# Finer-grained hand-overs around the token transposes, the second FFN product and the output store, with the next chunk's first attention steps issued earlier

A Trainium2 kernel in raw Bass, reviewed for correctness before it was run.

## The reference

~~~python
import numpy as np
import jax
import jax.numpy as jnp
def _softmax(x, axis=-1):
    return jax.nn.softmax(x, axis=axis)
def _gelu(x):
    return jax.nn.gelu(x, approximate=True)
def _silu(x):
    return jax.nn.silu(x)
def _sigmoid(x):
    return jax.nn.sigmoid(x)
def _layernorm(x, axis=-1, eps=1e-05):
    m = jnp.mean(x, axis=axis, keepdims=True)
    v = jnp.var(x, axis=axis, keepdims=True)
    return (x - m) / jnp.sqrt(v + eps)
def _scatter_add(tgt, idx, src, axis=0):
    return tgt.at[idx].add(src)
def _segment_sum(src, seg, n):
    return jax.ops.segment_sum(src, seg, n)
kernel_name = 'mk_vit_tower_cls_d1_tok_img1024_r4_96278c'
def setup_inputs(seed: int=0):
    np.random.seed(seed)
    _w = jnp.asarray
    def _rec_inputs():
        import jax
        import jax.numpy as jnp
        _rk = jax.random.key(seed)
        x = -0.00016672 + 0.999947 * jax.random.normal(jax.random.fold_in(_rk, 1), (64, 3, 96, 96), jnp.float32)
        cls_tok = 0.02 * jax.random.normal(jax.random.fold_in(_rk, 5), (1, 1, 256), jnp.float32)
        return (x, cls_tok)
    x, cls_tok = _rec_inputs()
    def _L0_tok_setup():
        import jax, jax.numpy as jnp
        import numpy as np
        B, C, H, W = (64, 3, 96, 96)
        P = 16
        HP, WP = (H // P, W // P)
        N = HP * WP
        F = C * P * P
        D = 256
        key = jax.random.key(seed)
        k1, k2, k3, k4, k5 = jax.random.split(key, 5)
        data = jax.random.normal(k1, (B, C, H, W), dtype=jnp.float32)
        lim = 1.0 / np.sqrt(F)
        W_lin = jax.random.uniform(k2, (D, F), minval=-lim, maxval=lim, dtype=jnp.float32)
        b_lin = jax.random.uniform(k3, (D,), minval=-lim, maxval=lim, dtype=jnp.float32)
        class_token = jax.random.normal(k4, (1, 1, D), dtype=jnp.float32)
        position_embeddings = jax.random.normal(k5, (1, N + 1, D), dtype=jnp.float32)
        return {'data': data, 'W_lin': W_lin, 'b_lin': b_lin, 'class_token': class_token, 'position_embeddings': position_embeddings}
    _L0_tok_all = _L0_tok_setup()
    _L0_tok_in = {k: v for k, v in _L0_tok_all.items() if k in ('W_lin', 'b_lin', 'class_token', 'position_embeddings')}
    del _L0_tok_all
    def _L0_attn_setup():
        import jax, jax.numpy as jnp
        import numpy as np
        FOCUS = 3
        EPS = 1e-06
        def _norm_last(t):
            return t / jnp.sum(t, axis=-1, keepdims=True)
        key = jax.random.key(seed)
        ks = jax.random.split(key, 6)
        B, N, C = (4, 1024, 256)
        s = 0.02
        return {'x': jax.random.normal(ks[0], (B, N, C), jnp.float32), 'w_qkv': jax.random.normal(ks[1], (3 * C, C), jnp.float32) * s, 'w_proj': jax.random.normal(ks[2], (C, C), jnp.float32) * s, 'b_proj': jax.random.normal(ks[3], (C,), jnp.float32) * s, 'w_dwc': jax.random.normal(ks[4], (C, 3), jnp.float32) * s, 'b_dwc': jax.random.normal(ks[5], (C,), jnp.float32) * s}
    _L0_attn_all = _L0_attn_setup()
    _L0_attn_in = {k: v for k, v in _L0_attn_all.items() if k in ('w_qkv', 'w_proj', 'b_proj', 'w_dwc', 'b_dwc')}
    del _L0_attn_all
    def _L0_ffn_setup():
        import jax, jax.numpy as jnp
        import numpy as np
        TEMPERATURE = 0.5
        CAPACITY_FACTOR = 1.25
        TOP_K = 1
        key = jax.random.key(seed)
        ks = jax.random.split(key, 5)
        B, S, D, H, E = (4, 512, 256, 512, 8)
        s = 0.02
        return {'x': jax.random.normal(ks[0], (B, S, D), jnp.float32), 'gate_w': jax.random.normal(ks[1], (E, D), jnp.float32) * s, 'gate_b': jnp.zeros((E,), jnp.float32), 'rms_w': jnp.ones((E,), jnp.float32), 'w1': jax.random.normal(ks[2], (E, D, H), jnp.float32) * s, 'b1': jnp.zeros((E, H), jnp.float32), 'w2': jax.random.normal(ks[3], (E, H, D), jnp.float32) * s, 'b2': jnp.zeros((E, D), jnp.float32)}
    _L0_ffn_all = _L0_ffn_setup()
    _L0_ffn_in = {k: v for k, v in _L0_ffn_all.items() if k in ('gate_w', 'gate_b', 'rms_w', 'w1', 'b1', 'w2', 'b2')}
    del _L0_ffn_all
    return {'x': x, 'cls_tok': cls_tok, 'L0_tok_W_lin': _L0_tok_in['W_lin'], 'L0_tok_b_lin': _L0_tok_in['b_lin'], 'L0_tok_class_token': _L0_tok_in['class_token'], 'L0_tok_position_embeddings': _L0_tok_in['position_embeddings'], 'L0_attn_w_qkv': _L0_attn_in['w_qkv'], 'L0_attn_w_proj': _L0_attn_in['w_proj'], 'L0_attn_b_proj': _L0_attn_in['b_proj'], 'L0_attn_w_dwc': _L0_attn_in['w_dwc'], 'L0_attn_b_dwc': _L0_attn_in['b_dwc'], 'L0_ffn_gate_w': _L0_ffn_in['gate_w'], 'L0_ffn_gate_b': _L0_ffn_in['gate_b'], 'L0_ffn_rms_w': _L0_ffn_in['rms_w'], 'L0_ffn_w1': _L0_ffn_in['w1'], 'L0_ffn_b1': _L0_ffn_in['b1'], 'L0_ffn_w2': _L0_ffn_in['w2'], 'L0_ffn_b2': _L0_ffn_in['b2']}
def reference(x, cls_tok, L0_tok_W_lin, L0_tok_b_lin, L0_tok_class_token, L0_tok_position_embeddings, L0_attn_w_qkv, L0_attn_w_proj, L0_attn_b_proj, L0_attn_w_dwc, L0_attn_b_dwc, L0_ffn_gate_w, L0_ffn_gate_b, L0_ffn_rms_w, L0_ffn_w1, L0_ffn_b1, L0_ffn_w2, L0_ffn_b2):
    import jax
    import jax.numpy as jnp
    def _L0_tok_ref(data, W_lin, b_lin, class_token, position_embeddings):
        import jax, jax.numpy as jnp
        import numpy as np
        B, C, H, W = (64, 3, 96, 96)
        P = 16
        HP, WP = (H // P, W // P)
        N = HP * WP
        F = C * P * P
        D = 256
        b = data.shape[0]
        x = data.reshape(b, C, HP, P, WP, P)
        x = x.transpose(0, 2, 4, 1, 3, 5).reshape(b, N, F)
        x = jnp.einsum('bnf,df->bnd', x, W_lin) + b_lin
        cls = jnp.broadcast_to(class_token, (b, 1, D))
        out = jnp.concatenate([cls, x], axis=1) + position_embeddings
        return out
    def _L0_attn_ref(x, w_qkv, w_proj, b_proj, w_dwc, b_dwc):
        import jax, jax.numpy as jnp
        import numpy as np
        FOCUS = 3
        EPS = 1e-06
        def _norm_last(t):
            return t / jnp.sum(t, axis=-1, keepdims=True)
        B, N, C = x.shape
        H = 16
        d = C // H
        qkv = jnp.einsum('bnc,oc->bno', x, w_qkv).reshape(B, N, 3, H, d)
        qkv = jnp.transpose(qkv, (2, 0, 3, 1, 4))
        q, k, v = (qkv[0], qkv[1], qkv[2])
        q = _norm_last(jax.nn.relu(q) + EPS)
        k = _norm_last(jax.nn.relu(k) + EPS)
        q = _norm_last(q ** FOCUS)
        k = _norm_last(k ** FOCUS)
        kv = jnp.einsum('bhnd,bhne->bhde', k, v)
        z = 1.0 / (jnp.einsum('bhnd,bhd->bhn', q, k.sum(axis=2)) + EPS)
        out = jnp.einsum('bhnd,bhde,bhn->bhne', q, kv, z)
        out = jnp.transpose(out, (0, 2, 1, 3)).reshape(B, N, C)
        xp = jnp.pad(out, ((0, 0), (1, 1), (0, 0)))
        conv = xp[:, 0:N, :] * w_dwc[:, 0] + xp[:, 1:N + 1, :] * w_dwc[:, 1] + xp[:, 2:N + 2, :] * w_dwc[:, 2] + b_dwc
        out = out + conv
        return jnp.einsum('bnc,oc->bno', out, w_proj) + b_proj
    def _L0_ffn_ref(x, gate_w, gate_b, rms_w, w1, b1, w2, b2):
        import jax, jax.numpy as jnp
        import numpy as np
        TEMPERATURE = 0.5
        CAPACITY_FACTOR = 1.25
        TOP_K = 1
        B, S, D = x.shape
        E = gate_w.shape[0]
        xf = x.reshape(-1, D)
        N = xf.shape[0]
        logits = xf @ gate_w.T + gate_b
        eps = jnp.finfo(logits.dtype).eps
        ms = jnp.mean(logits * logits, axis=-1, keepdims=True)
        logits = logits * jax.lax.rsqrt(ms + eps) * rms_w
        gates = jax.nn.softmax(logits / TEMPERATURE, axis=-1)
        g, idx = jax.lax.top_k(gates, TOP_K)
        g, idx = (g[:, 0], idx[:, 0])
        capacity = min(int(np.ceil(N * TOP_K / E * CAPACITY_FACTOR)), N)
        counts = jnp.zeros((E,), jnp.int32).at[idx].add(1)
        active = (counts > 0) & (capacity >= 1)
        mask = active[idx].astype(gates.dtype)
        masked = g * mask
        norm_g = masked / (masked + 1e-06)
        h = jax.nn.gelu(jnp.einsum('nd,edh->neh', xf, w1) + b1, approximate=False)
        y = jnp.einsum('neh,ehd->ned', h, w2) + b2
        out = (y * norm_g[:, None, None]).sum(axis=1)
        return out.reshape(B, S, D)
    h = _L0_tok_ref(x, L0_tok_W_lin, L0_tok_b_lin, L0_tok_class_token, L0_tok_position_embeddings)
    h = jnp.concatenate([jnp.broadcast_to(cls_tok, (h.shape[0], 1, h.shape[2])), h], axis=1)
    h = h + _L0_attn_ref(_layernorm(h, axis=-1), L0_attn_w_qkv, L0_attn_w_proj, L0_attn_b_proj, L0_attn_w_dwc, L0_attn_b_dwc)
    h = h + _L0_ffn_ref(_layernorm(h, axis=-1), L0_ffn_gate_w, L0_ffn_gate_b, L0_ffn_rms_w, L0_ffn_w1, L0_ffn_b1, L0_ffn_w2, L0_ffn_b2)
    return h
_drawn_inputs = setup_inputs
def setup_inputs(seed=0):
    import zlib
    import numpy as np
    out = dict(_drawn_inputs(seed))
    spreads = {'L0_ffn_gate_b': (0.0, 2.0),
     'L0_ffn_rms_w': (1.0, 0.6),
     'L0_ffn_b1': (0.0, 0.1),
     'L0_ffn_b2': (0.0, 0.1)}
    factors = {'L0_tok_b_lin': 3.157,
     'L0_attn_b_proj': 2.768,
     'L0_attn_w_dwc': 57.012,
     'L0_attn_b_dwc': 6.87,
     'L0_ffn_gate_w': 64.0,
     'cls_tok': 3.844}
    for name, (base, spread) in spreads.items():
        noise = np.random.default_rng([zlib.crc32(name.encode()), seed]).standard_normal(out[name].shape)
        drawn = base * np.exp(spread * noise) if base else spread * noise
        out[name] = jnp.asarray(drawn.astype(out[name].dtype))
    for name, factor in factors.items():
        out[name] = (out[name] * factor).astype(out[name].dtype)
    return out
~~~

## The kernel before

This version passed the check below.

Parts that the change does not touch are left out, as marked.

~~~python
from contextlib import ExitStack
import concourse.bass as bass
from concourse import mybir
F32 = mybir.dt.float32
F32R = mybir.dt.float32r
ALU = mybir.AluOpType
ACT = mybir.ActivationFunctionType
AX = mybir.AxisListType.X
IMAGES, CHAN, SIDE, PATCH = 64, 3, 96, 16
GRID = SIDE // PATCH
PATCHES = GRID * GRID
SEQ = PATCHES + 2
D = 256
KT = D // 128
PIX = CHAN * PATCH * PATCH
PKT = PIX // 128
HEADS, HD = 16, 16
EXPERTS, HID = 8, 512
MT = EXPERTS * HID // 128
ATT_PIECES = 4
PIECES = ATT_PIECES + MT
CHUNKS = 8
IMG = IMAGES // CHUNKS
TOK = IMG * SEQ
PTOK = IMG * PATCHES
TI = 3
TT = TI * SEQ
TILE0 = [0, 3, 5]
NT = len(TILE0)
HPK = 128 // HD
KVW = TI * 128 + TI
DUP = 128
KVE = 2 * NT * KT
NUMW = 128 + HPK
ATT_EPS = 1e-6
LN_EPS = 1e-5
RMS_EPS = 1.1920928955078125e-07
GATE_SCALE = 2.0
NORM_EPS = 1e-6
GBUF = 2
SBUF_G = 4
LAG = 3
LATE = (4, 6, 16, 17, 18, 19, 22, 26, 31)
FIRST_PARTS = [range(0, 1), range(1, 3), range(3, PKT)]
LOADS = (4, 4, 4, 8, 16)
KEEP_CLOCK = {0: 1, 4: 9, 22: 4, 26: 8, 31: 8}
SPLIT_X = {27: (0,), 28: (1, 2), 29: (3, 4), 30: (5,)}
POOL_ATT = 2
FIRST_LO = MT // 2
SPLIT_HI = {0: 2, 1: 2, 4: 4, 11: 4, 15: 4, 18: 4, 24: 6, 26: 6}
def load_of(m):
    return next(i for i in range(len(LOADS)) if m < sum(LOADS[:i + 1]))
def kv_bank(j):
    return (1, 0, 2, 1, 0, 3)[j]
def spread(q, t):
    ap = q[:, :, t, :]
    (pitch, parts), (k_step, k_n), _ = ap.ap
    return bass.AP(ap.tensor, ap.offset, [[pitch, parts], [k_step, k_n], [TT + SEQ, TI], [1, SEQ]])
def vit_block(nc, x_p, w_lin, gate_w, w_pieces, vecs, b1, rows, consts, out):
    with ExitStack() as ctx:
        def sb(name, shape, dt=F32):
            return ctx.enter_context(nc.sbuf_tensor(name, shape, dt))
        def under(name, shape, dt=F32):
            with nc.sbuf_tensor(name, shape, dt) as t:
                return t
        def sem(name):
            return ctx.enter_context(nc.semaphore(name))
# ... lines 68 to 76 left out
        NV = SEQ - 1 + 1 + 1 + 1 + 3 + 1 + EXPERTS
        vec_sb = sb("vec_sb", [128, KT, NV])
        b1_sb = sb("b1_sb", [128, MT])
        row_sb = sb("row_sb", [TT, D + 2 * EXPERTS])
        con_sb = sb("con_sb", [128, 128 + 128 + HPK + TI])
# ... lines 82 to 99 left out
        neg_half = sb("neg_half", [TT, NT])
        feat_h = sb("feat_h", [128, KT, IMG, SEQ])
        tok_hb = sb("tok_hb", [TT, NT, D])
        tok_a = sb("tok_a", [TT, NT, D])
        feat_1 = sb("feat_1", [128, KT, TOK])
        feat_2 = sb("feat_2", [128, KT, TOK])
        x_hi = under("x_hi", [128, PKT, PTOK], F32R)
# ... lines 107 to 110 left out
        x2_lo = sb("x2_lo", [128, KT, TOK], F32R)
        g_hi = sb("g_hi", [128, SBUF_G, TOK], F32R)
        g_lo = sb("g_lo", [128, SBUF_G, TOK], F32R)
        q_spread = sb("q_spread", [128, KT, NT, TI * TT])
        tok_h2n = under("tok_h2n", [TT, NT, D])
# ... lines 116 to 132 left out
        ps_a = ctx.enter_context(nc.psum_tensor("ps_a", [128, 4, 512], F32))
        ps_h = ctx.enter_context(nc.psum_tensor("ps_h", [128, 2, 512], F32))
        ps_y = ctx.enter_context(nc.psum_tensor("ps_y", [128, KT, 512], F32))
        ps_tok01 = ps_a[0:TT, 0:2, :].rearrange("p b n -> p (b n)")[:, 0:NT * D].rearrange("p (t d) -> p t d", t=NT)
        ps_tok23 = ps_a[0:TT, 2:4, :].rearrange("p b n -> p (b n)")[:, 0:NT * D].rearrange("p (t d) -> p t d", t=NT)
        ps_feat01 = ps_a[:, 0:2, 0:TOK]
        ps_feat23 = ps_a[:, 2:4, 0:TOK]
# ... lines 140 to 157 left out
        patch_ps = sem("patch_ps")
        h_feat = sem("h_feat")
        h_tok = sem("h_tok")
        stat1 = sem("stat1")
        rstd1 = sem("rstd1")
# ... lines 163 to 186 left out
        c_mid = sem("c_mid")
        c_add = sem("c_add")
        c_hi = sem("c_hi")
        c_lo = sem("c_lo")
        proj_ps = sem("proj_ps")
        h2_ready = sem("h2_ready")
        stat2 = sem("stat2")
        rstd2 = sem("rstd2")
        xn2 = sem("xn2")
        x2_ps = sem("x2_ps")
        x2_f = sem("x2_f")
        logit_ps = sem("logit_ps")
        gate_v = sem("gate_v")
        gate_rms = sem("gate_rms")
        gate_t = sem("gate_t")
        x2_hi_ok = sem("x2_hi_ok")
        x2_lo_ok = sem("x2_lo_ok")
        h2_moved = sem("h2_moved")
        hid_ps = sem("hid_ps")
        gelu_ok = sem("gelu_ok")
        g_hi_ok = sem("g_hi_ok")
        g_lo_ok = sem("g_lo_ok")
        y_part = sem("y_part")
        y_feat = sem("y_feat")
        y_tok = sem("y_tok")
        out_sb = sem("out_sb")
        stored = sem("stored")
        GSTEPS = 15
        LSTEPS = NT + 7
        TABLES = KT + KT + 4 + 2 * KT
        feat_toks = [slice(SEQ * i, SEQ * i + TT) for i in TILE0]
        def load_lin(queue, h):
            ks = slice(FIRST_PARTS[h].start, FIRST_PARTS[h].stop)
            queue.dma_start(lin_raw[:, ks, :], w_lin[:, ks, :]).then_inc(ld_x0[h], 16)
        block = ctx.enter_context(nc.Block())
        @block.sync
        def _(sp):
            for h, ks in enumerate(FIRST_PARTS):
                sp.dma_start(x_raw[:, ks.start:ks.stop, :], x_p[0][:, ks.start:ks.stop, :]).then_inc(ld_x0[h], 16)
                if h > 0:
                    load_lin(sp, h)
            first = 0
            for i, n in enumerate(LOADS):
                if i == 1:
                    sp.dma_start(row_sb[:, :], rows).then_inc(ld_rows, 16)
                    sp.dma_start(b1_sb[:, :], b1).then_inc(ld_rows, 16)
                if i == 2:
                    sp.wait_ge(patch_ps, KT)
                    sp.dma_start(x_raw[:, :, :], x_p[1]).then_inc(ld_x, 16)
                sp.dma_start(w_raw[:, first:first + n, :], w_pieces[:, first:first + n, :]).then_inc(ld_w[i], 16)
                first += n
            sp.dma_start(gate_sb[:, :, :], gate_w).then_inc(ld_gate, 16)
            def load_next(c):
                sp.wait_ge(num_ps, (c + 1) * NT + NT)
                sp.dma_start(x_raw[:, :, :], x_p[c + 2]).then_inc(ld_x, 16)
            def store(c):
                sp.wait_ge(out_sb, c * NT + NT)
                sp.dma_start(out[c, 0:2 * TT, :].rearrange("(t p) d -> p t d", t=2),
                             tok_b[:, 0:2, :]).then_inc(stored, 16)
                sp.dma_start(out[c, 2 * TT:TOK, :], tok_b[3 * TT - TOK:TT, 2, :]).then_inc(stored, 16)
            with sp.Fori(0, CHUNKS - 2) as c:
                load_next(c)
                store(c)
            store(CHUNKS - 2)
            store(CHUNKS - 1)
            sp.wait_ge(stored, 32 * CHUNKS + 32)
        @block.tensor
        def _(pe):
            def patch_1(mt):
                if mt == 0:
                    pe.wait_ge(ld_x, 16)
                for k in range(PKT):
                    mm = pe.matmul(ps_h[:, mt, 0:PTOK], lin_raw[:, k, mt * 128:mt * 128 + 128],
                                   x_raw[:, k, :], start=(k == 0), stop=(k == PKT - 1))
                mm.then_inc(patch_ps, 1)
            def patch(p, mt):
                for k in range(PKT):
                    if mt == 0:
                        pe.wait_ge(x_lo_ok, (p - 2) * PKT + k + 1)
                    for n, (w, x) in enumerate(((lin_hi, x_hi), (lin_lo, x_hi), (lin_hi, x_lo))):
                        mm = pe.matmul(ps_a[:, mt, 0:PTOK], w[:, k, mt * 128:mt * 128 + 128], x[:, k, :],
                                       start=(k == 0 and n == 0), stop=(k == PKT - 1 and n == 2))
                mm.then_inc(patch_ps, 1)
            def to_tok(dst, src, done):
                for t in range(NT):
                    for k in range(KT):
                        mm = pe.transpose(dst[:, t, k * 128:k * 128 + 128], src[:, k, feat_toks[t]], ident)
                mm.then_inc(done, 1)
            def to_feat(a, dst, src, ready, per, done):
                for t in range(NT):
                    if t < per:
                        pe.wait_ge(ready, a * per + t + 1)
                    for k in range(KT):
                        mm = pe.transpose(dst[:, k, feat_toks[t]], src[:, t, k * 128:k * 128 + 128],
                                          ident[0:TT, 0:TT])
                mm.then_inc(done, 1)
            def kv_tiles(tiles):
                for t in tiles:
                    for k in range(KT):
                        for n, (x, w) in enumerate(((att_hi, qkv[0]), (att_hi, qkv[1]), (att_lo, qkv[0]))):
                            mm = pe.matmul(ps_a[0:TT, 1 + t, :], x[:, k, feat_toks[t]], w[:, k, D:3 * D],
                                           start=(k == 0 and n == 0), stop=(k == KT - 1 and n == 2))
                    mm.then_inc(kv_ps, 1)
            def q_features(mt):
                cols = slice(mt * 128, mt * 128 + 128)
                for k in range(KT):
                    for n, (w, x) in enumerate(((qkv[0], att_hi), (qkv[1], att_hi), (qkv[0], att_lo))):
                        mm = pe.matmul(ps_a[:, 0, 0:TOK], w[:, k, cols], x[:, k, :],
                                       start=(k == 0 and n == 0), stop=(k == KT - 1 and n == 2))
                mm.then_inc(q_ps, 1)
            def kv_product(a, j):
                t, k = j // KT, j % KT
                c0 = DUP if t == NT - 1 else 0
                if k == 0:
                    pe.wait_ge(v_ready, a * NT + t + 1)
                if j in (3, 4):
                    pe.wait_ge(kvp_sb, a * KVE + 2 * (j - 3) + 2)
                pe.matmul(ps_a[:, kv_bank(j), c0:KVW], tok_a[:, t, k * 128:k * 128 + 128],
                          v_masked[:, t % 2, k, c0:KVW], start=True, stop=True).then_inc(kvp_ps, 1)
            def numerators(a, t):
                pe.wait_ge(kvp_sb, a * KVE + (KVE if t == 2 else 2 * 4))
                for k in range(KT):
                    for i in range(TI):
                        kv = kv_sb[:, 1, k, TI - 1, :] if t == NT - 1 and i == 0 else kv_sb[:, t % 2, k, i, :]
                        mm = pe.matmul(ps_a[0:TT, 1 + t, k * 256:k * 256 + NUMW],
                                       q_spread[:, k, t, i * TT:i * TT + TT], kv, start=(i == 0), stop=(i == TI - 1))
                mm.then_inc(num_ps, 1)
            def attend(a, s):
                if s == 0:
                    pe.wait_ge(h_feat, a * KT + KT)
                    to_tok(ps_tok01, feat_h[:, :, :, :].rearrange("p k i s -> p k (i s)"), h_tok)
                if s == 4:
                    to_feat(a, ps_feat23, tok_a, xn1, NT, x1_ps)
                if s == 6:
                    pe.wait_ge(x1_lo, a * KT + KT)
                    pe.wait_ge(hb_ready, a + 1)
                    kv_tiles([0, 1])
                if s == 7:
                    kv_tiles([2])
                    q_features(0)
                if s == 10:
                    pe.wait_ge(q_relu, a * KT + 1)
                    q_features(1)
                if s == 14:
                    pe.wait_ge(k_norm, a + 1)
                    kv_product(a, 0)
                    pe.wait_ge(q_relu, a * KT + KT)
                    kv_product(a, 1)
                if s == 15:
                    kv_product(a, 2)
                if s == 16:
                    kv_product(a, 3)
                    kv_product(a, 4)
                    kv_product(a, 5)
# ... lines 341 to 349 left out
                if s == 26:
                    pe.wait_ge(c_lo, a * KT + KT)
                    for t in range(NT):
                        for k in range(KT):
                            for n, (x, w) in enumerate(((att_hi, proj[0]), (att_hi, proj[1]), (att_lo, proj[0]))):
                                mm = pe.matmul(ps_tok01[:, t, :], x[:, k, feat_toks[t]], w[:, k, :],
                                               start=(k == 0 and n == 0), stop=(k == KT - 1 and n == 2))
                        if t >= NT - 2:
                            mm.then_inc(proj_ps, 1)
                if s == 31:
                    to_feat(a, ps_feat23, tok_a, xn2, NT, x2_ps)
            def logits(a):
                pe.wait_ge(x2_f, a * KT + KT)
                for t in range(NT):
                    for k in range(KT):
                        mm = pe.matmul(ps_a[0:TT, 3, t * 128:t * 128 + 128], feat_2[:, k, feat_toks[t]],
                                       gate_sb[:, k, :], start=(k == 0), stop=(k == KT - 1))
                mm.then_inc(logit_ps, 1)
            def three_passes(dst, w_cols, m, hi, lo, first, last):
                for n, (w, x) in enumerate(((w_hi, hi), (w_lo, hi), (w_hi, lo))):
                    mm = pe.matmul(dst, w[:, ATT_PIECES + m, w_cols], x, start=(first and n == 0), stop=(last and n == 2))
                return mm
            def hidden(c, m):
                if m == 0:
                    pe.wait_ge(x2_lo_ok, c * KT + KT)
                if m in (0, FIRST_LO):
                    pe.wait_ge(w_lo_ok, FIRST_LO if m == 0 else MT)
                if m >= 2:
                    pe.wait_ge(gelu_ok, c * MT + m - 1)
                for k in range(KT):
                    mm = three_passes(ps_h[:, m % 2, 0:TOK], slice(k * 128, k * 128 + 128), m,
                                      x2_hi[:, k, :], x2_lo[:, k, :], k == 0, k == KT - 1)
                mm.then_inc(hid_ps, 1)
            def back(c, m):
                pe.wait_ge(g_lo_ok, c * MT + m + 1)
                for k in range(KT):
                    mm = three_passes(ps_y[:, k, 0:TOK], slice(256 + k * 128, 256 + k * 128 + 128), m,
                                      g_hi[:, m % SBUF_G, :], g_lo[:, m % SBUF_G, :], m == 0, m == MT - 1)
                mm.then_inc(y_part, 1)
            def body(c, with_attend, with_patch):
                for m in range(MT):
                    hidden(c, m)
                    if with_attend and m not in LATE:
                        attend(c + 1, m)
                    if m >= LAG:
                        back(c, m - LAG)
                    if with_attend and m in LATE:
                        attend(c + 1, m)
                if with_patch:
                    patch(c + 2, 0)
                for m in range(MT - LAG, MT):
                    back(c, m)
                if with_attend:
                    logits(c + 1)
                if with_patch:
                    patch(c + 2, 1)
                pe.wait_ge(y_feat, c * KT + KT)
                if with_attend:
                    pe.wait_ge(gate_v, (c + 1) * GSTEPS + 1)
                to_tok(ps_tok23, feat_1, y_tok)
            def keep_clock(n, src):
                for _ in range(n):
                    pe.matmul(ps_y[:, 0, 0:256], src[:, 0:128], src[:, 0:256], start=True, stop=True)
            pe.wait_ge(blank, 1)
            keep_clock(3, feat_1[:, 0, :])
            for h, ks in enumerate(FIRST_PARTS):
                pe.wait_ge(ld_x0[h], 32)
                for mt in range(KT):
                    for k in ks:
                        mm = pe.matmul(ps_a[:, mt, 0:PTOK], lin_raw[:, k, mt * 128:mt * 128 + 128],
                                       x_raw[:, k, :], start=(k == 0), stop=(k == PKT - 1))
                    if ks.stop == PKT:
                        mm.then_inc(patch_ps, 1)
            pe.wait_ge(table, TABLES)
            pe.wait_ge(zeroed, 1)
            pe.wait_ge(ld_small, 32)
            for s in range(MT):
                if s == 6:
                    pe.wait_ge(att_pool_ok, POOL_ATT)
                    pe.wait_ge(att_lo_ok, ATT_PIECES - POOL_ATT)
                if s in KEEP_CLOCK:
                    keep_clock(KEEP_CLOCK[s], con_sb)
                attend(0, s)
                if s == 4:
                    patch_1(0)
# ... lines 435 to 439 left out
            with pe.Fori(0, CHUNKS - 2) as c:
                body(c, True, True)
            body(CHUNKS - 2, True, False)
            body(CHUNKS - 1, False, False)
        @block.scalar
        def _(act):
            def attend(a, s, c=None):
                if s == 4:
                    act.wait_ge(x1_ps, a + 1)
                    for k in range(KT):
                        act.activation(att_hi[:, k, :], ps_feat23[:, k, :], ACT.Copy).then_inc(x1_hi, 1)
                for t in {7: (0, 1), 8: (2,)}.get(s, ()):
                    if c is not None and t == 0:
                        act.wait_ge(stored, 32 * c + 32)
                    act.wait_ge(k_relu, a * NT + t + 1)
                    act.activation(tok_b[:, t, :], tok_a[:, t, :], ACT.Square).then_inc(k_sq, 1)
                if s in (8, 10, 15):
                    t = {8: 0, 10: 1, 15: 2}[s]
                    if t == 2:
                        act.wait_ge(kvp_ps, a * NT * KT + KT)
                    for i in range(1 if t == NT - 1 else 0, TI):
                        v = act.activation(v_masked[:, t % 2, :, i * 128:i * 128 + 128],
                                           ps_a[0:TT, 1 + t, D:2 * D].rearrange("p (k e) -> p k e", k=KT),
                                           ACT.Copy, scale=img_mask[:, i:i + 1])
                    v.then_inc(v_ready, 1)
                if s == 11:
                    act.wait_ge(q_relu, a * KT + KT)
                    act.activation(feat_1[:, :, :], feat_2[:, :, :], ACT.Square).then_inc(q_sq, 1)
                if s == 22:
                    act.wait_ge(o_ps, a + 1)
                    for k in range(KT):
                        act.activation(feat_1[:, k, :], ps_a[:, 2 + k, 0:TOK], ACT.Identity,
                                       bias=b_dwc[:, k, :], scale=w_mid[:, k:k + 1]).then_inc(c_mid, 1)
                if s == 24:
                    for k in range(KT):
                        act.wait_ge(c_add, a * 2 * KT + 2 * k + 2)
                        act.activation(att_hi[:, k, :], feat_1[:, k, :], ACT.Copy).then_inc(c_hi, 1)
                if s == 31:
                    act.wait_ge(x2_ps, a + 1)
# ... lines 479 to 482 left out
                    act.wait_ge(h2_ready, 2 * c + 2)
                    act.activation(tok_h2c[:, :, :], tok_h2n[:, :, :], ACT.Copy).then_inc(h2_moved, 1)
                if s == 14:
                    act.wait_ge(gate_v, c * GSTEPS + 8)
                    act.activation(lg[:, 2, :, :], lg[:, 1, :, :], ACT.Tanh, scale=GATE_SCALE / 2).then_inc(gate_t, 1)
            def split_patches(c, s):
                if s == 27:
                    act.wait_ge(ld_x, 16 * c + 32)
                    act.wait_ge(proj_ps, 2 * c + 4)
                for k in SPLIT_X.get(s, ()):
                    act.activation(x_hi[:, k, :], x_raw[:, k, :], ACT.Copy).then_inc(x_hi_ok, 1)
            def body(c, with_attend, with_patch):
                for m in range(MT):
                    act.wait_ge(hid_ps, c * MT + m + 1)
                    if m >= GBUF:
                        act.wait_ge(g_lo_ok, c * MT + m - GBUF + 1)
                    act.activation(gel[:, m % GBUF, :], ps_h[:, m % 2, 0:TOK], ACT.Gelu,
                                   bias=b1_sb[:, m:m + 1]).then_inc(gelu_ok, 1)
                    current(c, m)
                    if with_attend:
                        attend(c + 1, m, c)
                    if with_patch:
                        split_patches(c, m)
                act.wait_ge(y_part, c * MT + MT)
                for k in range(KT):
                    act.activation(feat_1[:, k, :], ps_y[:, k, 0:TOK], ACT.Identity,
                                   bias=b2_sum[:, k:k + 1]).then_inc(y_feat, 1)
            load_lin(act, 0)
            act.dma_start(vec_sb[:, :, :], vecs).then_inc(ld_small, 16)
            act.dma_start(con_sb[:, :], consts).then_inc(ld_small, 16)
            def split_hi(m):
                act.wait_ge(ld_w[load_of(m)], 16)
                act.activation(w_hi[:, m, :], w_raw[:, m, :], ACT.Copy).then_inc(w_hi_ok, 1)
            act.wait_ge(ld_small, 32)
            act.wait_ge(table, TABLES)
            for m in range(ATT_PIECES):
                split_hi(m)
            m = ATT_PIECES
            act.wait_ge(ld_rows, 32)
            for s in range(MT):
                attend(0, s)
                for _ in range(SPLIT_HI.get(s, 0)):
                    split_hi(m)
                    m += 1
                if s == 20:
                    act.wait_ge(patch_ps, 2 * KT)
                    act.activation(lin_hi[:, :, :], lin_raw[:, :, :], ACT.Copy).then_inc(lin_hi_ok, 1)
            with act.Fori(0, CHUNKS - 2) as c:
                body(c, True, True)
            body(CHUNKS - 2, True, False)
            body(CHUNKS - 1, False, False)
        @block.vector
        def _(dve):
            def f32(ap):
                return ap.bitcast(F32)
            def half_stats(a, src, stat):
                for t in range(NT):
                    dve.bn_stats(stats[:, t, :], src[:, t, :]).then_inc(stat, 1)
            def layer_stats(a, stat):
                base = a * LSTEPS
# ... lines 543 to 551 left out
                dve.scalar_tensor_tensor(out=var_e[:, :], in0=ls[:, 3, :], scalar=0.25, in1=ls[:, 4, :],
                                         op0=ALU.mult, op1=ALU.add).then_inc(stat, 1)
            def normalise(a, src, done):
                for t in range(NT):
                    dve.tensor_scalar(tok_a[:, t, :], src[:, t, :], mean[:, t:t + 1], rstd[:, t:t + 1],
                                      ALU.subtract, ALU.mult).then_inc(done, 1)
            def kv_evacuate(a, j):
                t, k = j // KT, j % KT
                dve.wait_ge(kvp_ps, a * NT * KT + j + 1)
                first = 1 if t == NT - 1 else 0
                if j == 2 * KT:
                    dve.wait_ge(num_ps, a * NT + 1)
# ... lines 564 to 568 left out
                dve.scalar_tensor_tensor(out=kv_sb[:, t % 2, k, first:TI, 128:NUMW],
# ... lines 570 to 573 left out
                                         op0=ALU.add, op1=ALU.mult).then_inc(kvp_sb, 1)
            def attend(a, s, running=False):
                heads = lambda ap: ap.rearrange("p t (h e) -> p (t h) e", e=HD)
                if s == 0:
                    dve.wait_ge(h_tok, a + 1)
                    half_stats(a, ps_tok01, stat1)
                if s == 1:
                    layer_stats(a, stat1)
                if s == 2:
                    dve.wait_ge(rstd1, a + 1)
                    normalise(a, ps_tok01, xn1)
                if s == 3:
                    dve.tensor_tensor(tok_hb[:, :, :], ps_tok01,
                                      b_proj.unsqueeze(1).to_broadcast([TT, NT, D]), ALU.add).then_inc(hb_ready, 1)
                if s == 4:
# ... lines 589 to 600 left out
                if s == 8:
                    relu_q(0)
                if s == 11 and running:
                    dve.wait_ge(h2_moved, a)
                    dve.tensor_copy(v_masked[:, 0, :, TI * 128:KVW],
# ... lines 606 to 623 left out
                if s == 12:
                    dve.wait_ge(q_sq, a + 1)
                    for t in range(NT):
                        dve.tensor_tensor(spread(q_spread, t),
                                          feat_1[:, :, feat_toks[t]].rearrange("p k (i s) -> p k i s", i=TI),
                                          feat_2[:, :, feat_toks[t]].rearrange("p k (i s) -> p k i s", i=TI),
                                          ALU.mult).then_inc(q_cube, 1)
# ... lines 631 to 645 left out
                if s == 23:
                    o_img = ps_feat23.rearrange("p k (i s) -> p k i s", s=SEQ)
                    c_img = feat_1[:, :, :].rearrange("p k (i s) -> p k i s", s=SEQ)
                    for k in range(KT):
                        for side in range(2):
                            dst = c_img[:, k, :, 1:SEQ] if side == 0 else c_img[:, k, :, 0:SEQ - 1]
                            src = o_img[:, k, :, 0:SEQ - 1] if side == 0 else o_img[:, k, :, 1:SEQ]
                            if side == 0:
                                dve.wait_ge(c_mid, a * KT + k + 1)
                            else:
                                dve.wait_ge(c_add, a * 2 * KT + 2 * k + 1)
                            dve.scalar_tensor_tensor(out=dst, in0=src, scalar=dwc[:, k, 2 * side:2 * side + 1],
                                                     in1=dst, op0=ALU.mult, op1=ALU.add).then_inc(c_add, 1)
                if s == 24:
                    for k in range(KT):
                        dve.wait_ge(c_hi, a * KT + k + 1)
                        dve.tensor_tensor(att_lo[:, k, :], feat_1[:, k, :], f32(att_hi[:, k, :]),
                                          ALU.subtract).then_inc(c_lo, 1)
                if s == 27:
                    dve.wait_ge(hb_ready, a + 1)
                    for b, tiles in enumerate((slice(0, 2), slice(2, 3))):
                        dve.wait_ge(proj_ps, 2 * a + b + 1)
                        dve.tensor_tensor(tok_h2n[:, tiles, :], ps_tok01[:, tiles, :], tok_hb[:, tiles, :],
                                          ALU.add).then_inc(h2_ready, 1)
                    dve.wait_ge(h2_ready, 2 * a + 2)
# ... lines 671 to 715 left out
                dve.tensor_reduce(gs[:, 4, :], lg[:, 1, :, :], AX, ALU.add).then_inc(gate_v, 1)
                dve.wait_ge(gate_v, a * GSTEPS + 13)
                dve.tensor_scalar(gs[:, 5, :], gs[:, 4, :], NORM_EPS, 1.0, ALU.mult, ALU.add).then_inc(gate_v, 1)
                dve.wait_ge(gate_v, a * GSTEPS + 14)
                dve.reciprocal(gate_n[:, :], gs[:, 5, :]).then_inc(gate_v, 1)
            def split_input(a, running):
                if running:
                    dve.wait_ge(hid_ps, a * MT)
                for k in range(KT):
                    dve.wait_ge(x2_f, a * KT + k + 1)
                    dve.tensor_copy(x2_hi[:, k, :], feat_2[:, k, :]).then_inc(x2_hi_ok, 1)
                    dve.wait_ge(x2_hi_ok, a * KT + k + 1)
                    dve.tensor_tensor(x2_lo[:, k, :], feat_2[:, k, :], f32(x2_hi[:, k, :]),
                                      ALU.subtract).then_inc(x2_lo_ok, 1)
            def add_position(p, ps=ps_a):
                for k in range(KT):
                    dve.wait_ge(patch_ps, p * KT + k + 1)
                    dve.tensor_tensor(feat_h[:, k, :, 2:SEQ],
                                      ps[:, k, 0:PTOK].rearrange("p (i s) -> p i s", i=IMG),
                                      pos_sb[:, k, :].unsqueeze(1).to_broadcast([128, IMG, PATCHES]),
                                      ALU.add).then_inc(h_feat, 1)
            def body(c, with_attend, with_patch):
                for m in range(MT):
                    dve.wait_ge(gelu_ok, c * MT + m + 1)
                    if m >= SBUF_G:
                        dve.wait_ge(y_part, c * MT + m - SBUF_G + 1)
                    dve.tensor_copy(g_hi[:, m % SBUF_G, :], gel[:, m % GBUF, :]).then_inc(g_hi_ok, 1)
                    dve.wait_ge(g_hi_ok, c * MT + m + 1)
                    dve.tensor_tensor(g_lo[:, m % SBUF_G, :], gel[:, m % GBUF, :], f32(g_hi[:, m % SBUF_G, :]),
                                      ALU.subtract).then_inc(g_lo_ok, 1)
                    current(c, m)
                    if with_attend:
                        attend(c + 1, m, True)
                if with_attend:
                    split_input(c + 1, True)
                    add_gate_bias(c + 1)
                if with_patch:
                    add_position(c + 2)
                dve.wait_ge(y_tok, c + 1)
                dve.wait_ge(h2_moved, c + 1)
                dve.wait_ge(gate_v, c * GSTEPS + GSTEPS)
                dve.wait_ge(stored, 32 * c + 32)
                for t in range(NT):
                    dve.scalar_tensor_tensor(out=tok_b[:, t, :], in0=ps_tok23[:, t, :], scalar=gate_n[:, t:t + 1],
                                             in1=tok_h2c[:, t, :], op0=ALU.mult, op1=ALU.add).then_inc(out_sb, 1)
            dve.memset(feat_1[:, 0, :], 0.0).then_inc(blank, 1)
            dve.wait_ge(ld_small, 32)
            for k in range(KT):
                dve.tensor_scalar(pos_sb[:, k, :], pos_raw[:, k, 1:SEQ - 1], blin_raw[:, k, :], None,
                                  ALU.add).then_inc(table, 1)
            for k in range(KT):
                dve.tensor_scalar(feat_h[:, k, :, 1], class_raw[:, k, :].to_broadcast([128, IMG]),
                                  pos_raw[:, k, 0:1], None, ALU.add).then_inc(table, 1)
            dve.tensor_copy(feat_h[:, 0, :, 0], cls_raw[:, 0, :].to_broadcast([128, IMG])).then_inc(table, 1)
            dve.tensor_copy(feat_h[:, 1, :, 0], cls_raw[:, 1, :].to_broadcast([128, IMG])).then_inc(table, 1)
            dve.tensor_scalar(w_mid[:, :], dwc[:, :, 1], 1.0, None, ALU.add).then_inc(table, 1)
            dve.tensor_reduce(b2_sum[:, :], b2_raw, AX, ALU.add).then_inc(table, 1)
# ... lines 773 to 777 left out
            add_position(0)
            for s in range(MT):
                if s == 3:
                    dve.wait_ge(ld_rows, 32)
                if s in (2, 4):
                    m = POOL_ATT + s // 2 - 1
                    dve.wait_ge(w_hi_ok, m + 1)
                    dve.tensor_tensor(w_lo[:, m, :], w_raw[:, m, :], f32(w_hi[:, m, :]),
                                      ALU.subtract).then_inc(att_lo_ok, 1)
                attend(0, s)
                if s == 11:
                    add_position(1, ps_h)
# ... lines 790 to 795 left out
            with dve.Fori(0, CHUNKS - 2) as c:
                body(c, True, True)
            body(CHUNKS - 2, True, False)
            body(CHUNKS - 1, False, False)
        @block.gpsimd
        def _(pool):
# ... lines 802 to 805 left out
            pool.sem_inc(stored, 32)
            def power(dst, src, done):
                pool.tensor_tensor(dst, src, neg_half[:, :], ALU.pow).then_inc(done, 1)
            def split_lo(pieces, done=w_lo_ok):
                for m in pieces:
                    pool.wait_ge(w_hi_ok, m + 1)
                    pool.tensor_tensor(w_lo[:, m, :], w_raw[:, m, :], w_hi[:, m, :].bitcast(F32),
                                       ALU.subtract).then_inc(done, 1)
            def norm1(a):
                pool.wait_ge(stat1, a * LSTEPS + LSTEPS)
# ... lines 816 to 847 left out
def kernel(**inputs):
# ... lines 849 to 859 left out
    proj = rows_on_partitions(g["L0_attn_w_proj"].T).reshape(128, -1, 512).transpose(1, 0, 2)
    w1 = g["L0_ffn_w1"].transpose(1, 0, 2).reshape(KT, 128, MT, 128).transpose(2, 1, 0, 3).reshape(MT, 128, D)
    w2 = g["L0_ffn_w2"].reshape(MT, 128, D)
    vecs = np.concatenate([g["L0_tok_position_embeddings"][0].T, g["L0_tok_class_token"][0].T, g["cls_tok"][0].T,
                           g["L0_tok_b_lin"][:, None], g["L0_attn_w_dwc"], g["L0_attn_b_dwc"][:, None],
# ... lines 865 to 870 left out
    sent = {
# ... lines 872 to 875 left out
        "vecs": rows_on_partitions(vecs),
        "b1": g["L0_ffn_b1"].reshape(MT, 128).T,
        "rows": np.broadcast_to(rows, (TT, rows.size)),
        "consts": consts,
# ... lines 880 to 882 left out
    args = {n: nc.dram_tensor(n, v.shape, mybir.dt.from_np(v.dtype), kind="ExternalInput").ap() for n, v in sent.items()}
    out = nc.dram_tensor("out", (IMAGES, SEQ, D), F32, kind="ExternalOutput").ap()
# ... lines 885 to 888 left out
~~~

## The change

The change shortens the seam between two chunks. PE transposes the next chunk's features to token layout before it starts the current chunk's first hidden piece, and DVE runs its first five attention steps one slot earlier. Coarse waits become per-half waits: `to_tok` waits for each 128-feature half separately, a new semaphore `y_done` lets ACT evacuate one half of the FFN sum while PE finishes the other, and the first two output tiles are stored before the third is written.

~~~diff
--- before.py
+++ after.py
@@ -39,8 +39,9 @@
 NORM_EPS = 1e-6
 GBUF = 2
 SBUF_G = 4
 LAG = 3
+EARLY = (0,)
 LATE = (4, 6, 16, 17, 18, 19, 22, 26, 31)
 FIRST_PARTS = [range(0, 1), range(1, 3), range(3, PKT)]
 LOADS = (4, 4, 4, 8, 16)
 KEEP_CLOCK = {0: 1, 4: 9, 22: 4, 26: 8, 31: 8}
@@ -206,8 +207,9 @@
         gelu_ok = sem("gelu_ok")
         g_hi_ok = sem("g_hi_ok")
         g_lo_ok = sem("g_lo_ok")
         y_part = sem("y_part")
+        y_done = sem("y_done")
         y_feat = sem("y_feat")
         y_tok = sem("y_tok")
         out_sb = sem("out_sb")
         stored = sem("stored")
@@ -239,11 +241,12 @@
             def load_next(c):
                 sp.wait_ge(num_ps, (c + 1) * NT + NT)
                 sp.dma_start(x_raw[:, :, :], x_p[c + 2]).then_inc(ld_x, 16)
             def store(c):
-                sp.wait_ge(out_sb, c * NT + NT)
+                sp.wait_ge(out_sb, c * NT + 2)
                 sp.dma_start(out[c, 0:2 * TT, :].rearrange("(t p) d -> p t d", t=2),
                              tok_b[:, 0:2, :]).then_inc(stored, 16)
+                sp.wait_ge(out_sb, c * NT + NT)
                 sp.dma_start(out[c, 2 * TT:TOK, :], tok_b[3 * TT - TOK:TT, 2, :]).then_inc(stored, 16)
             with sp.Fori(0, CHUNKS - 2) as c:
                 load_next(c)
                 store(c)
@@ -266,11 +269,12 @@
                     for n, (w, x) in enumerate(((lin_hi, x_hi), (lin_lo, x_hi), (lin_hi, x_lo))):
                         mm = pe.matmul(ps_a[:, mt, 0:PTOK], w[:, k, mt * 128:mt * 128 + 128], x[:, k, :],
                                        start=(k == 0 and n == 0), stop=(k == PKT - 1 and n == 2))
                 mm.then_inc(patch_ps, 1)
-            def to_tok(dst, src, done):
-                for t in range(NT):
-                    for k in range(KT):
+            def to_tok(dst, src, done, ready, before):
+                for k in range(KT):
+                    pe.wait_ge(ready, before + k + 1)
+                    for t in range(NT):
                         mm = pe.transpose(dst[:, t, k * 128:k * 128 + 128], src[:, k, feat_toks[t]], ident)
                 mm.then_inc(done, 1)
             def to_feat(a, dst, src, ready, per, done):
                 for t in range(NT):
@@ -312,10 +316,9 @@
                                        q_spread[:, k, t, i * TT:i * TT + TT], kv, start=(i == 0), stop=(i == TI - 1))
                 mm.then_inc(num_ps, 1)
             def attend(a, s):
                 if s == 0:
-                    pe.wait_ge(h_feat, a * KT + KT)
-                    to_tok(ps_tok01, feat_h[:, :, :, :].rearrange("p k i s -> p k (i s)"), h_tok)
+                    to_tok(ps_tok01, feat_h[:, :, :, :].rearrange("p k i s -> p k (i s)"), h_tok, h_feat, a * KT)
                 if s == 4:
                     to_feat(a, ps_feat23, tok_a, xn1, NT, x1_ps)
                 if s == 6:
                     pe.wait_ge(x1_lo, a * KT + KT)
@@ -384,13 +387,18 @@
                 pe.wait_ge(g_lo_ok, c * MT + m + 1)
                 for k in range(KT):
                     mm = three_passes(ps_y[:, k, 0:TOK], slice(256 + k * 128, 256 + k * 128 + 128), m,
                                       g_hi[:, m % SBUF_G, :], g_lo[:, m % SBUF_G, :], m == 0, m == MT - 1)
-                mm.then_inc(y_part, 1)
+                    if m == MT - 1:
+                        mm.then_inc(y_done, 1)
+                    elif k == KT - 1:
+                        mm.then_inc(y_part, 1)
             def body(c, with_attend, with_patch):
                 for m in range(MT):
+                    if with_attend and m in EARLY:
+                        attend(c + 1, m)
                     hidden(c, m)
-                    if with_attend and m not in LATE:
+                    if with_attend and m not in EARLY + LATE:
                         attend(c + 1, m)
                     if m >= LAG:
                         back(c, m - LAG)
                     if with_attend and m in LATE:
@@ -402,12 +410,11 @@
                 if with_attend:
                     logits(c + 1)
                 if with_patch:
                     patch(c + 2, 1)
-                pe.wait_ge(y_feat, c * KT + KT)
                 if with_attend:
                     pe.wait_ge(gate_v, (c + 1) * GSTEPS + 1)
-                to_tok(ps_tok23, feat_1, y_tok)
+                to_tok(ps_tok23, feat_1, y_tok, y_feat, c * KT)
             def keep_clock(n, src):
                 for _ in range(n):
                     pe.matmul(ps_y[:, 0, 0:256], src[:, 0:128], src[:, 0:256], start=True, stop=True)
             pe.wait_ge(blank, 1)
@@ -502,10 +509,10 @@
                     if with_attend:
                         attend(c + 1, m, c)
                     if with_patch:
                         split_patches(c, m)
-                act.wait_ge(y_part, c * MT + MT)
                 for k in range(KT):
+                    act.wait_ge(y_done, c * KT + k + 1)
                     act.activation(feat_1[:, k, :], ps_y[:, k, 0:TOK], ACT.Identity,
                                    bias=b2_sum[:, k:k + 1]).then_inc(y_feat, 1)
             load_lin(act, 0)
             act.dma_start(vec_sb[:, :, :], vecs).then_inc(ld_small, 16)
@@ -735,18 +742,20 @@
                                       pos_sb[:, k, :].unsqueeze(1).to_broadcast([128, IMG, PATCHES]),
                                       ALU.add).then_inc(h_feat, 1)
             def body(c, with_attend, with_patch):
                 for m in range(MT):
+                    if with_attend and m == 0:
+                        attend(c + 1, 0, True)
                     dve.wait_ge(gelu_ok, c * MT + m + 1)
                     if m >= SBUF_G:
-                        dve.wait_ge(y_part, c * MT + m - SBUF_G + 1)
+                        dve.wait_ge(y_part, c * (MT - 1) + m - SBUF_G + 1)
                     dve.tensor_copy(g_hi[:, m % SBUF_G, :], gel[:, m % GBUF, :]).then_inc(g_hi_ok, 1)
                     dve.wait_ge(g_hi_ok, c * MT + m + 1)
                     dve.tensor_tensor(g_lo[:, m % SBUF_G, :], gel[:, m % GBUF, :], f32(g_hi[:, m % SBUF_G, :]),
                                       ALU.subtract).then_inc(g_lo_ok, 1)
                     current(c, m)
-                    if with_attend:
-                        attend(c + 1, m, True)
+                    if with_attend and m != 4:
+                        attend(c + 1, m + 1 if m < 4 else m, True)
                 if with_attend:
                     split_input(c + 1, True)
                     add_gate_bias(c + 1)
                 if with_patch:
~~~

## The check

The check is the build for the chip, then a run in the instruction-level simulator with its race detector on. The run must end, and the outputs must be finite and agree with the reference within bounds. The ways it can end:

A. it passes
B. a data race: two accesses to the same memory (SBUF, PSUM or DRAM) that nothing orders, a PSUM bank conflict among them
C. a semaphore race: a wait that different increments can meet, or an increment or clear that is not ordered with a wait and can change what the wait sees
D. deadlock or hang: instructions wait on each other for ever, whether the build finds the cycle, the simulator stops, or the run times out
E. NaN or inf turns up in an output or on the way
F. wrong values: finite, but they differ from the reference by more than the check allows
G. a read of memory that was never written or still holds another tile's data, or an access out of bounds
H. the build refuses the kernel: no space, an operand or instruction that the hardware rules do not allow, or a check of the builder such as low-precision accumulation
I. the chip stops the program with an error

## The review, before the run

**Least trusted: `to_tok` on `ps_tok01`, waiting per half on `h_feat`.** The old code waited for `h_feat >= a*KT + KT` before any transpose. The new loop is `for k` outside, `pe.wait_ge(ready, before + k + 1)`, then `for t in range(NT)`. The k=0 pass therefore starts once `add_position` has finished only its k=0 half.

The source is safe, because `feat_h[:, 0]` is complete by then. The destination is the doubtful part.
- `ps_tok01` lays 3 x 256 = 768 columns over banks 0 and 1 of `ps_a`. Tiles t=0 and t=1 fill bank 0. Tile t=2 begins at column 512, which is bank 1 column 0.
- So k=0, t=2 writes bank 1, columns 0:128, partitions 0:114.
- Bank 1 also holds the patch product for k=1. DVE reads it in `add_position` as `ps[:, k, 0:PTOK]`, with PTOK = 288, and only then raises `h_feat` to `a*KT + 2`.

PE has seen only `a*KT + 1` when it writes there. Columns 0:128 on 114 partitions are shared by a PE write and a DVE read.

Other waits that might order the two:
- In the prologue PE waits for `table`, `zeroed` and `ld_small`. The visible `table` increments come before `add_position(0)` on DVE, and neither of the others signals its k=1 half. `keep_clock(1, con_sb)` only costs time.
- In the loop, `gate_v >= (c+1)*GSTEPS+1` is raised by `add_gate_bias`, before `add_position(c+2)`.
- `y_feat` comes from ACT.
- `x2_lo_ok` in `hidden` comes from `split_input`, also before `add_position`. With `EARLY` it is waited for after the transpose anyway.

Nothing closes the gap. It exists for a=0 and for a=2..7. Only a=1 escapes, because `add_position(1, ps_h)` reads other banks. The DVE read lasts about (120+288)/0.96 = 425 ns, so timing may often hide the overlap, but no semaphore orders it. The Trainium skill's PSUM page also names a TensorE write against a VectorE read in one bank and quadrant as a collision. If the write lands first, `feat_h` k=1 takes wrong values.

**`to_tok` on `ps_tok23`.** It has the same shape, and t=2 lands in bank 3. The logits in bank 3 are covered by the `gate_v` wait, which still precedes the transposes. The x2 features are covered by `x2_f`. Safe.

**`y_part` / `y_done`.** `y_part` now rises MT-1 = 31 per trip. DVE waits for `c*31 + m - 3`, at most `c*31 + 28`, which is back(m-4), the right slot owner. Slots 0..3 of the next trip are covered by `y_tok`. `y_done` rises 2 per trip and ACT waits for `c*2 + k + 1`. Each `ps_y` half is its own bank, so ACT reading half 0 does not meet PE writing half 1. The next `start` on `ps_y` follows PE's `y_feat` waits.

**DVE shift.** Steps run as 0 before m=0, then 1..4 at m=0..3, none at m=4, and 5..31 as before. Each step runs once. At m=3 DVE waits for ACT's step 4.
- ACT at m=4 needs `hid_ps` 5 and `g_lo_ok` 3, both available.
- PE at m=4 needs `gelu_ok` 3, `g_lo_ok` 2 for back(1), and `xn1`, which DVE issued at m=1.

There is no cycle. `h_tok` before m=0 comes from PE's early `attend`, whose `h_feat` was raised in the previous trip.

**Store.** The first DMA waits for two `out_sb` counts and reads tiles 0:2 while DVE writes tile 2, so the two are disjoint. Waits on `stored` remain full multiples of 32.

**Transposes in k-outer order.** They never accumulate, so flag clears within a shared bank are harmless. All 768 columns are still written.

Numerics, shapes and dtypes are unchanged. One more semaphore should fit.

A 0.08, B 0.85, C 0.02, D 0.02, E 0.005, F 0.015, G 0.005, H 0.004, I 0.001.

Forecast: B.

## The result

The version failed with a data race.

~~~text
PsumBankConflict: PSUM bank conflict (core 0): DVE READ(ps_a) and the earlier PE WRITE(ps_a) both use PSUM bank 1, partitions 0-31, and nothing orders them: the earlier instruction is PE instruction #19 and engine DVE is only synchronized with PE instructions through #15. Two engines may not access one 2048-byte PSUM bank within the same 32-partition quadrant at the same time, reads included and whether or not their bytes overlap (here partitions 0-113 on PE and 0-127 on DVE): the bank is one single-ported RAM per partition and the hardware does not arbitrate. On trn2 the NEFF runs to completion and NRT reports TRAINIUM_NC_ERROR_TYPE_PSUM_COLLISION (NRT_EXEC_COMPLETED_WITH_ERR, code 1004), a colliding read can return corrupted data and a colliding Activation or DVE write is mostly dropped; measured for every pairing of a PE write, an Activation read or write and a DVE read or write in one block, clean across quadrants and across banks. Order the two with a semaphore wait, or put them on different banks. (neuron-cc's scheduler fences such pairs, in a pass concourse does not run; Tile serializes the accesses to each PSUM bank.)
Prior Instruction I-143 :  PE Matmult out=[dt.float32@ps_a_set+512:[[2048, 114], [1, 128]]] in=[dt.float32@con_sb_set:[[267, 128], [1, 128]], dt.float32@feat_h_set+190:[[608, 128], [1, 114]]] start_tensor_calc=True stop_tensor_calc=True is_transpose=True tile_size=(128, 128) tile_position=(0, 0) 
Current Instruction I-2731 : DVE TensorTensor wait:S[patch_ps]>=2 out=[dt.float32@feat_h_set+306:[[608, 128], [38, 8], [1, 36]]] in=[dt.float32@ps_a_set+512:[[2048, 128], [1, 288]], dt.float32@pos_sb_set+36:[[72, 128], [0, 8], [1, 36]]] op=AluOpType.add  update:S[h_feat]++1
~~~

## The repair

A later version passed the same check. Against the failing version:

~~~diff
--- before.py
+++ after.py
@@ -264,21 +264,22 @@
                 mm.then_inc(patch_ps, 1)
             def patch(p, mt):
                 for k in range(PKT):
                     if mt == 0:
                         pe.wait_ge(x_lo_ok, (p - 2) * PKT + k + 1)
                     for n, (w, x) in enumerate(((lin_hi, x_hi), (lin_lo, x_hi), (lin_hi, x_lo))):
                         mm = pe.matmul(ps_a[:, mt, 0:PTOK], w[:, k, mt * 128:mt * 128 + 128], x[:, k, :],
                                        start=(k == 0 and n == 0), stop=(k == PKT - 1 and n == 2))
                 mm.then_inc(patch_ps, 1)
-            def to_tok(dst, src, done, ready, before):
+            def to_tok(dst, src, done, ready=None, before=0):
                 for k in range(KT):
-                    pe.wait_ge(ready, before + k + 1)
+                    if ready is not None:
+                        pe.wait_ge(ready, before + k + 1)
                     for t in range(NT):
                         mm = pe.transpose(dst[:, t, k * 128:k * 128 + 128], src[:, k, feat_toks[t]], ident)
                 mm.then_inc(done, 1)
             def to_feat(a, dst, src, ready, per, done):
                 for t in range(NT):
                     if t < per:
                         pe.wait_ge(ready, a * per + t + 1)
                     for k in range(KT):
                         mm = pe.transpose(dst[:, k, feat_toks[t]], src[:, t, k * 128:k * 128 + 128],
@@ -311,19 +312,20 @@
                 pe.wait_ge(kvp_sb, a * KVE + (KVE if t == 2 else 2 * 4))
                 for k in range(KT):
                     for i in range(TI):
                         kv = kv_sb[:, 1, k, TI - 1, :] if t == NT - 1 and i == 0 else kv_sb[:, t % 2, k, i, :]
                         mm = pe.matmul(ps_a[0:TT, 1 + t, k * 256:k * 256 + NUMW],
                                        q_spread[:, k, t, i * TT:i * TT + TT], kv, start=(i == 0), stop=(i == TI - 1))
                 mm.then_inc(num_ps, 1)
             def attend(a, s):
                 if s == 0:
-                    to_tok(ps_tok01, feat_h[:, :, :, :].rearrange("p k i s -> p k (i s)"), h_tok, h_feat, a * KT)
+                    pe.wait_ge(h_feat, a * KT + KT)
+                    to_tok(ps_tok01, feat_h[:, :, :, :].rearrange("p k i s -> p k (i s)"), h_tok)
                 if s == 4:
                     to_feat(a, ps_feat23, tok_a, xn1, NT, x1_ps)
                 if s == 6:
                     pe.wait_ge(x1_lo, a * KT + KT)
                     pe.wait_ge(hb_ready, a + 1)
                     kv_tiles([0, 1])
                 if s == 7:
                     kv_tiles([2])
                     q_features(0)
~~~

## Which parts matter

Each of these was run through the same check:

- only the part of the repair at lines 273 to 275 (from `def to_tok(dst, src, done, ready, before):`) of the failing version: failed with a data race, as before

## Why

**The fault.** `attend` at `s == 0` now calls `to_tok(ps_tok01, ..., h_tok, h_feat, a * KT)`. Inside `to_tok`, `for k in range(KT)` is outermost and `pe.wait_ge(ready, before + k + 1)` guards each half. For a=0 the three k=0 transposes wait inside `to_tok` for no more than `h_feat >= 1`.

That wait covers the source of the k=0 pass, but only part of its destination. `ps_tok01` packs NT x D = 3 x 256 columns across banks 0 and 1 of `ps_a`. Tiles t=0 and t=1 fill bank 0, and tile t=2 starts at element 512, the first of bank 1. The transpose k=0, t=2 therefore writes bank 1, columns 0:128, on TT = 114 partitions.

Bank 1 also holds the patch sums for mt=1. `add_position(0)` reads them as `ps[:, k, 0:PTOK]` at k=1, and that read is what raises `h_feat` to 2. The count of 1 says that DVE has finished reading bank 0 and nothing about bank 1.

**The message.** The prior instruction writes `ps_a_set+512` with [2048, 114] and [1, 128] from `feat_h_set+190`. With SEQ = 38 and `TILE0[2]` = 5, 190 is tile t=2 of k=0. The current instruction waits for `S[patch_ps]>=2`, reads 288 elements at `ps_a_set+512` and writes `feat_h_set+306`. That is k=1 of `add_position(0)`, since 8 x 38 + 2 = 306.

The instruction numbers agree if matmuls and transposes are counted from 1. The sequence is three of `keep_clock(3, ...)`, twelve patch matmuls (#4 to #15), one `keep_clock` matmul at s=0 (#16), then transposes t=0, 1, 2 at k=0 (#17 to #19). The last patch matmul, #15, raises `patch_ps` to 2, and it is the last PE instruction DVE knows of. PE in turn has seen DVE no further than the increment that brought `h_feat` to 1; the `blank` and `table` increments it also waited for come earlier on DVE. So #19 and the k=1 read are unordered in both directions.

**The repair.** The cure is the change in `attend`: `pe.wait_ge(h_feat, a * KT + KT)` returns before the call, and the call no longer passes `h_feat`. `h_feat` rises on each `add_position` instruction, so the wait puts every transpose of this call behind both DVE reads. This is real ordering, so it cures the fault and does not merely quiet the check.

The signature `ready=None, before=0` and the `if ready is not None` only allow the call without a semaphore. Run alone, that part failed with the same data race, because the call still passed `h_feat, a * KT`. The `attend` part was not run alone. With the old signature its three-argument call would lack two required arguments. The smallest edit by reading would keep the failing call and put the full `h_feat` wait in front of it (not run).

The k-outer transpose order, `EARLY`, `y_done`, the per-half `y_feat` waits, the earlier DVE steps and the split store all remain in the version that passed. None of them is the fault.

**Not settled.** The tool stopped at a=0. By reading, a=2..7 have the same gap and a=1 does not, because `add_position(1, ps_h)` reads other banks. No run shows either. The output values of the failing version are also not shown.

## On a chip

Yes, whenever the two accesses overlap: the Trainium skill's PSUM page and the tool message both say that a TensorE write and a VectorE read of one bank and quadrant raise a collision with status 1004, and that the read can return wrong data. By the code, the transpose also overwrites patch sums in columns 0:128 of bank 1, so DVE would read wrong values even without a simultaneous access if the write lands first. Whether they meet on a given chip run is a matter of timing that nothing shown measures.

## The review in hindsight

The review was right, and named the exact pair the tool reported. The deciding step was to ask what the awaited count protects in the destination: "So k=0, t=2 writes bank 1, columns 0:128, partitions 0:114", set against DVE's k=1 read, which comes before the second `h_feat` increment. It then went through `table`, `zeroed`, `ld_small`, `gate_v`, `y_feat` and `x2_lo_ok` for another edge and found none.

One remark is weak: "timing may often hide the overlap". The 425 ns estimate gives the length of the DVE read but not when PE's third transpose begins. In the run shown, the tool lists the PE write as the prior instruction. The claim about a=2..7 rests on reading alone, since the tool stopped at a=0.

## What to carry to other kernels

When one wait for all halves is split into a wait per half, check the destination as well as the source: a count that makes the input ready may also have been the only thing freeing the output buffer. Map each output tile to its PSUM bank with numbers, because a packed view such as three 256-column tiles over two banks can put the first half's last tile into the bank that the second half still occupies. Order PSUM by bank and quadrant, reads included, as the Trainium skill's PSUM page demands.
